# A change to a kernel

A Trainium2 kernel in raw Bass. Each change is traced through the code before it is run; then its result is given, and at the end why.

## The inputs

From the reference program:

~~~python
kernel_name = 'mk_cond_seq_d2_seqx_r4_9a159a'
~~~

The reference program's inputs, by name, type and shape:

~~~text
x: float32 [64, 64, 256]
cond_1024: float32 [64, 256]
mask_BxS_bf0: bool [64, 64]
L0_cond_Wqkv: float32 [256, 768]
L0_cond_Wproj: float32 [256, 256]
L0_cond_bproj: float32 [256]
L0_cond_W1: float32 [256, 1024]
L0_cond_b1: float32 [1024]
L0_cond_W2: float32 [1024, 256]
L0_cond_b2: float32 [256]
L0_cond_g1: float32 [256]
L0_cond_be1: float32 [256]
L0_cond_g2: float32 [256]
L0_cond_be2: float32 [256]
L0_cond_Wada: float32 [256, 1536]
L0_cond_bada: float32 [1536]
L1_cond_w_adaln1: float32 [512, 256]
L1_cond_b_adaln1: float32 [512]
L1_cond_w_adaln2: float32 [512, 256]
L1_cond_b_adaln2: float32 [512]
L1_cond_wq: float32 [256, 256]
L1_cond_bq: float32 [256]
L1_cond_wk: float32 [256, 256]
L1_cond_bk: float32 [256]
L1_cond_wv: float32 [256, 256]
L1_cond_bv: float32 [256]
L1_cond_wo: float32 [256, 256]
L1_cond_bo: float32 [256]
L1_cond_w1: float32 [1024, 256]
L1_cond_b1: float32 [1024]
L1_cond_w2: float32 [256, 1024]
L1_cond_b2: float32 [256]
~~~

## The kernel

This version passes the check below. Parts that the changes do not touch are left out, as marked.

~~~python
from contextlib import ExitStack
import numpy as np
import concourse.bass as bass
from concourse import mybir
F32 = mybir.dt.float32
F32R = mybir.dt.float32r
BF16 = mybir.dt.bfloat16
U8 = mybir.dt.uint8
ALU = mybir.AluOpType
ACT = mybir.ActivationFunctionType
AX = mybir.AxisListType
P = 128
NSEQ, S, D = 64, 64, 256
H, HD = 16, 16
MLP = 1024
BS = 8
NB = NSEQ // BS
BT = BS * S
NT = BT // P
KT = D // P
MC = MLP // P
PAIRS = P // (2 * HD)
PP = H // 4
VW = 4 * HD + 2
OT0 = 384
PARTS = (range(0, NT - 1), range(NT - 1, NT))
EPS = 1e-5
MASKED = -1e30
SCALE = HD ** -0.5
GROUP = 2
COLS = {}
for _name, _n in (("g1", 2), ("be1", 2), ("g2", 2), ("be2", 2), ("bada_sc_a", 2), ("bada_sh_a", 2),
                  ("bada_sc_m", 2), ("bada_sh_m", 2), ("b1_0", 8), ("sc1_1", 2), ("sh1_1", 2),
                  ("sc2_1", 2), ("sh2_1", 2), ("bq", 2), ("bk", 2), ("bv", 2), ("b1_1", 8),
# ... lines 35 to 41 stand in the diff
        self.before_attn, self.before_mlp, self.late = before_attn, before_mlp, late
def even_step(i):
    return Step((2 * i - 1, 0, i), (2 * i - 2, 1, i - 2), (2 * i, 1, i - 1), (1, i - 2), (0, i - 1))
def odd_step(i, last=False):
    nxt = (2 * i + 1, 1, i) if last else (2 * i + 1, 0, i + 1)
    return Step((2 * i, 1, i - 1), (2 * i - 1, 0, i), nxt, (0, i), (1, i - 2), late=last)
def schedule(eng, step):
    step(Step((0, 0, 0), None, (1, 0, 1)))
    step(Step((1, 0, 1), (0, 0, 0), (2, 1, 0), (0, 0), None, late=True))
# ... lines 51 to 58 left out
def wait(eng, sem, value):
    if isinstance(value, int) and value <= 0:
        return
    eng.wait_ge(sem, value)
def build(nc, a, out):
    with ExitStack() as ctx:
        def sb(name, shape, dt=F32):
            return ctx.enter_context(nc.sbuf_tensor(name, shape, dt))
        def sem(name):
            return ctx.enter_context(nc.semaphore(name))
        def sems(name):
            return [sem(f"{name}_l0"), sem(f"{name}_l1")]
        ident = sb("ident", [P, P])
        causal = sb("causal", [P, S], BF16)
# ... lines 73 to 79 stand in the diff
        mod_add = sb("mod_add", [P, 2, 2, KT, NSEQ])
        carrier = sb("carrier", [P, 1])
        gelu_carrier = sb("gelu_carrier", [P, 1])
        bk_par = sb("bk_par", [P, 2])
        half_neg = sb("half_neg", [P, NT])
        condT = sb("condT", [P, KT, NSEQ])
# ... lines 86 to 92 stand in the diff
        xm = [sb(f"xm_{part}", [P, KT, BT], F32R) for part in ("hi", "lo")]
        gate_bias = sb("gate_bias", [P, 2, D])
        gate_a = sb("gate_a", [P, NT, D])
        stats_a_buf = sb("stats_a", [P, NT, 6])
# ... lines 97 to 99 left out
        qexp = sb("qexp", [P, KT, BS, PAIRS, S])
        kpar = sb("kpar", [P, KT, 2, BT])
        vals = sb("vals", [P, BS, PP, VW])
        probs = sb("probs", [P, 4, H // 2 * S])
        probsT = sb("probsT", [P, 2, H // 2 * S])
# ... lines 105 to 111 stand in the diff
        gate_m = sb("gate_m", [P, NT, D])
        stats_m = sb("stats_m", [P, NT, 6])
        mv_m = sb("mv_m", [P, NT, 2])
        ve_m = sb("ve_m", [P, NT])
        rstd_m = sb("rstd_m", [P, NT])
        hid = sb("hid", [P, MC, BT])
        gated_m = sb("gated_m", [P, 2, D])
# ... lines 119 to 127 stand in the diff
            return x_in[1 if isinstance(b, int) and b == 1 else l]
        def attn_to(l, b):
            return x_attn[0 if isinstance(b, int) and b == NB - 1 else l]
        def mlp_to(l, b):
            return x_in[1] if l == 0 else attn_to(l, b)
        bank_s = [ctx.enter_context(nc.psum_tensor(f"bank_s{i}", [P, 512], F32)) for i in range(2)]
        bank_t = [ctx.enter_context(nc.psum_tensor(f"bank_t{i}", [P, 512], F32)) for i in range(2)]
        bank_o = [ctx.enter_context(nc.psum_tensor(f"bank_o{i}", [P, 512], F32)) for i in range(2)]
        bank_l = [ctx.enter_context(nc.psum_tensor(f"bank_l{i}", [P, 512], F32)) for i in range(2)]
        q_bank, k_bank = (bank_t[0], bank_s[0]), (bank_t[1], bank_s[1])
# ... lines 138 to 143 stand in the diff
        bk_ready, pool_const = sem("bk_ready"), sem("pool_const")
        silu_ready, mods_done, gates_done, fold_done = sem("silu_ready"), sem("mods_done"), sem("gates_done"), sem("fold_done")
        tables_ready, gates_ready = sem("tables_ready"), sem("gates_ready")
        x_loaded, gate_a_loaded, gate_m_loaded = sem("x_loaded"), sem("gate_a_loaded"), sem("gate_m_loaded")
        pad_loaded, pad_ready = sem("pad_loaded"), sem("pad_ready")
        stored = sem("stored")
        stats_done_a, var_done_a, rstd_done_a, xn_done_a = sem("stats_done_a"), sem("var_done_a"), sem("rstd_done_a"), sem("xn_done_a")
# ... lines 151 to 156 stand in the diff
        v_act, v_dve = sem("v_by_act"), sem("v_by_dve")
# ... lines 158 to 163 stand in the diff
        proj_gated = sem("proj_gated")
        proj_read = [proj_gated, attn_out[1]]
        bias_a, bias_m = sem("gated_bias_a"), sem("gated_bias_m")
        stats_done_m, aggr_done_m, var_done_m, rstd_done_m, xn_done_m = sem("stats_done_m"), sem("aggr_done_m"), sem("var_done_m"), sem("rstd_done_m"), sem("xn_done_m")
        xnT_done_m, mod_mul_m, mod_add_m = sem("xnT_done_m"), sem("mod_mul_m"), sem("mod_add_m")
        up_done, gelu_done, down_done = sem("up_done"), sem("gelu_done"), sem("down_done")
        res_m_ready, mlp_out = sems("res_m_ready"), sems("mlp_out")
        down_gated = sem("down_gated")
# ... lines 172 to 175 left out
        def col(name, k=0):
            at = COLS[name][0] + k
# ... lines 178 to 182 left out
        def _(sp):
            def load_x(b):
                sp.dma_start(attn_in(0, b)[:, :, :], x_v[b]).then_inc(x_loaded, 16)
            def load_gate(which, dst, b, loaded):
                for s in range(2):
                    src = gate_v[which, b, s]
                    sp.dma_start(dst[s * S:(s + 1) * S, :, :], src.unsqueeze(0).to_broadcast([S, NT, D])).then_inc(loaded, 8 * 2)
            def load_pad(at):
                sp.dma_start(pad_u8[:, :], a["pad"][bass.ds(at, BT)].unsqueeze(0).to_broadcast([P, BT])).then_inc(pad_loaded, 16)
            def load_stage(stages, name, loaded):
                for k in range(KT):
                    sp.dma_start(stages[k], a[name][k * P:(k + 1) * P, :]).then_inc(loaded, 16)
            wada_v = a["wada"].rearrange("(k p) n -> p k n", p=P)
            sp.dma_start(condT[:, :, :], a["condT"].rearrange("(k p) n -> p k n", p=P)).then_inc(cond_loaded, 16)
            load_x(0)
            sp.dma_start(wada[:, :, 0:2 * D], wada_v[:, :, 0:2 * D]).then_inc(wada_a_loaded, 16)
            sp.dma_start(cols[:, :], a["cols"]).then_inc(cols_loaded, 16)
            sp.dma_start(ident[:, :], a["ident"]).then_inc(ident_loaded, 16)
            load_stage(stage_wqkv[0], "wqkv0", wqkv_loaded[0])
# ... lines 202 to 211 stand in the diff
            load_stage(stage_w1[0], "w1_0", w1_loaded[0])
            load_stage(stage_wqkv[1], "wqkv1", wqkv_loaded[1])
            sp.wait_ge(gates_ready, 2)
            sp.dma_start(gate_dram.rearrange("g s d -> s g d"), gates[:, :, :]).then_inc(stored, 16)
            sp.wait_ge(stored, 16)
# ... lines 217 to 222 stand in the diff
            load_stage(stage_w1[1], "w1_1", w1_loaded[1])
            def step(st):
                if st.attn:
                    _, l, b = st.attn
                    more = not (isinstance(b, int) and b == NB - 1)
                if st.mlp:
                    _, lm, bm = st.mlp
                    if lm == 1:
                        if not st.attn:
                            for t in range(NT):
                                sp.wait_ge(mlp_out[1], NT * bm + t + 1)
                                sp.dma_start(out_v[bm][:, t, :], attn_to(1, bm)[:, t, :]).then_inc(stored, 16)
                            return
                        wait(sp, mlp_out[1], NT * (bm + 1))
                        sp.dma_start(out_v[bm], attn_to(1, bm)[:, :, :]).then_inc(stored, 16)
                if st.attn and l == 0 and more:
                    wait(sp, attn_out[0], NT * (b + 1))
# ... lines 240 to 244 left out
                if st.attn and l == 1 and more:
                    wait(sp, pad_ready, b + 1)
                if st.mlp and lm == 0 and not (isinstance(bm, int) and bm == NB - 1):
                    wait(sp, down_gated, NT * (bm + 1))
# ... lines 249 to 252 left out
            sp.wait_ge(stored, 16 * (NB + NT))
        @block.tensor
        def _(pe):
            seen = set()
            def first_use(sem_, value=16):
                if sem_.name not in seen:
                    seen.add(sem_.name)
                    pe.wait_ge(sem_, value)
            def norm_transposes(n, xn_done, done, banks, free):
                for part, tiles in enumerate(PARTS):
                    wait(pe, xn_done, NT * n + tiles.stop)
                    for k in range(KT):
                        if part == 0:
                            free(k)
                        for t in tiles:
                            mm = pe.transpose(banks[k][:, t * P:(t + 1) * P], xn[:, t, k * P:(k + 1) * P], ident[:, :])
                        if part == 1:
                            mm.then_inc(done, 1)
            def split_products(out_, lhs, rhs, hi_ready=None, rest_ready=None):
                terms = ((0, 0), (1, 0), (0, 1))
                passes = [(k, w, x) for k in range(KT) for w, x in terms[:2]] + [(k, *terms[2]) for k in range(KT)]
                for i, (k, w, x) in enumerate(passes):
                    if hi_ready and x == 0 and w == 0:
                        wait(pe, hi_ready[0], hi_ready[1] + k + 1)
                    if rest_ready and i == 2 * KT:
                        wait(pe, *rest_ready)
                    mm = pe.matmul(out_, lhs(k, w, x), rhs(k, w, x), start=(i == 0), stop=(i == len(passes) - 1))
                return mm
            def transposes_a(n, after_step=None):
                def free(k):
                    if after_step is not None:
                        wait(pe, masked, BS * after_step + 7 + k)
# ... lines 285 to 292 left out
            def qkv(n, l, st_mlp):
# ... lines 294 to 296 left out
                for j in range(KT):
                    for c, bank in enumerate((q_bank[j], k_bank[j])):
                        at = c * D + j * P
# ... lines 300 to 303 left out
                for t in range(NT):
# ... lines 305 to 309 left out
                    split_products(v_at[t], lambda k, w, x: xm[x][:, k, t * P:(t + 1) * P], lambda k, w, x: wqkv[l][w][:, k, 2 * D:3 * D]).then_inc(v_done, 1)
            def scores(n, l, b, s):
# ... lines 312 to 316 left out
                if s >= 2:
                    wait(pe, masked, BS * n + s - 1)
                bank = bank_s[s % 2]
                for j in range(KT):
                    for u in range(2):
                        pp = 2 * j + u
                        mm = pe.matmul(bank[:, pp * P:(pp + 1) * P].rearrange("p (e k) -> p e k", e=2), qexp[:, j, s, 2 * u:2 * u + 2, :].rearrange("p a q -> p (a q)"),
                                       kpar[:, j, :, s * S:(s + 1) * S], start=True, stop=True)
                mm.then_inc(scores_done, 1)
            def probs_transposes(n, s):
                wait(pe, probs_ready, BS * n + s + 1)
# ... lines 328 to 330 left out
                else:
                    wait(pe, probsT_ready, BS * n + s - 1)
                for pp in range(PP):
                    mm = pe.transpose(bank_t[s % 2][:, pp * P:(pp + 1) * P], probs[:, s % 4, pp * P:(pp + 1) * P], ident[:, :])
                mm.then_inc(probsT_done, 1)
            def pv(n, l, s, before):
# ... lines 337 to 343 stand in the diff
                    elif before[0] is not None:
                        wait(pe, proj_read[before[0]], NT * (before[1] + 1))
                for pp in range(PP):
                    mm = pe.matmul(bank_o[s % 2][:, pp * VW:(pp + 1) * VW], probsT[:, s % 2, pp * P:(pp + 1) * P], vals[:, s, pp, :], start=True, stop=True)
                mm.then_inc(pv_done, 1)
            def attn_transpose(n, s):
# ... lines 350 to 360 stand in the diff
                if c == 0:
                    wait(pe, mod_mul_m, KT * (m + 1))
                if c >= 2:
                    wait(pe, gelu_done, MC * m + c - 1)
                split_products(bank_l[c % 2][:, :], lambda k, w, x: w1[l][w][:, k, c * P:(c + 1) * P], lambda k, w, x: xm[x][:, k, :],
                               *(((hi_done_m, KT * m), (lo_done_m, KT * (m + 1))) if c == 0 else ())).then_inc(up_done, 1)
            def down(m, l, b, t, first=0, end=MC, alone=False):
                first_use(w2_loaded[l])
                bank = bank_l[t % 2] if not alone else bank_s[t % 2]
# ... lines 370 to 375 left out
                for c in range(first, end):
                    if alone and t == 0:
                        wait(pe, gelu_done, MC * m + c + 1)
                    mm = pe.matmul(bank[:, 0:D], hid[:, c, t * P:(t + 1) * P], w2[l][:, c, :], start=(c == 0), stop=(c == MC - 1))
                if end == MC:
                    mm.then_inc(down_done, 1)
            def mods(bank, weights, vec):
                for i, w in enumerate(weights):
                    for j in range(KT):
                        for k in range(KT):
                            o0 = (i * KT + j) * NSEQ
                            mm = pe.matmul(bank[:, o0:o0 + NSEQ], w[:, k, j * P:(j + 1) * P], vec[:, k, :], start=(k == 0), stop=(k == KT - 1))
                mm.then_inc(mods_done, 1)
            def mods_m0_and_gates():
                pe.wait_ge(wada_loaded, 16)
                pe.wait_ge(tables_ready, 1)
                mods(bank_l[0], [wada[:, :, at * D:(at + 1) * D] for at in (4, 3)], siluT)
                for g, at in enumerate((2, 5)):
                    for k in range(KT):
                        mm = pe.matmul(bank_o[0][0:NSEQ, g * D:(g + 1) * D], siluT[:, k, :], wada[:, k, at * D:(at + 1) * D], start=(k == 0), stop=(k == KT - 1))
                mm.then_inc(gates_done, 1)
# ... lines 397 to 406 stand in the diff
            mods(bank_l[0], [wada[:, :, at * D:(at + 1) * D] for at in (1, 0)], siluT)
            pe.wait_ge(ident_loaded, 16)
            transposes_a(0)
            def step(st):
# ... lines 411 to 419 left out
                if st.mlp:
                    m, lm, bm = st.mlp
# ... lines 422 to 477 left out
                if st.mlp:
                    down(m, lm, bm, 3, 4, 6)
                for s in (6, 7):
                    attn_transpose(n, s)
                if st.late:
                    down(m, lm, bm, 3, 6, 7)
                    project(n, l, 3)
                    down(m, lm, bm, 3, 7, MC)
                else:
                    if st.mlp:
                        down(m, lm, bm, 3, 6, MC)
                    project(n, l, 3)
                if st.nxt and st.late:
# ... lines 491 to 497 stand in the diff
            def tile_stats(n, x, t, arrived, st_, done, aggr):
                wait(dve, *arrived)
                wait(dve, aggr, NT * n)
                dve.bn_stats(st_[:, t, :], x[:, t, :]).then_inc(done, 1)
            def variances(n, part, st_, mv, ve, done, aggr, var, read):
                tiles = PARTS[part]
# ... lines 504 to 509 left out
                dve.tensor_scalar(ve[:, tiles.start:tiles.stop], mv[:, tiles.start:tiles.stop, 1], EPS, None, ALU.add).then_inc(var, 1)
            def normalise(n, part, x, mv, rstd, rstd_done, done):
                wait(dve, rstd_done, 2 * n + part + 1)
                for t in PARTS[part]:
                    dve.tensor_scalar(xn[:, t, :], x[:, t, :], mv[:, t, 0:1], rstd[:, t:t + 1], ALU.subtract, ALU.mult).then_inc(done, 1)
            def modulate(n, l, b, norm, banks, xnT_done, mul, add, last=None, soon=False):
# ... lines 516 to 523 left out
                def plus(k):
# ... lines 525 to 527 left out
                    dve.tensor_tensor(tmp, tmp, term, ALU.add).then_inc(add, 1)
# ... lines 529 to 535 left out
            def rest(n, hi, lo):
                for k in range(KT):
                    wait(dve, hi, KT * n + k + 1)
                    dve.tensor_tensor(xm[1][:, k, :], tmp_mod[:, k, :], xm[0][:, k, :].bitcast(F32), ALU.subtract).then_inc(lo, 1)
            def weights_rest(stages, w, hi, lo):
                for k in range(KT):
                    dve.wait_ge(hi, k + 1)
                    dve.tensor_tensor(w[1][:, k, :], stages[k], w[0][:, k, :].bitcast(F32), ALU.subtract).then_inc(lo, 1)
            def tile_stats_a(n, l, b, t):
                arrived = (x_loaded, 16 * (b + 1)) if l == 0 else (mlp_out[0], NT * b + t + 1)
                tile_stats(n, attn_in(l, b), t, arrived, stats_a_buf, stats_done_a, aggr_done_a)
# ... lines 547 to 559 left out
            def tile_stats_m(m, l, b, t):
                tile_stats(m, attn_to(l, b), t, (attn_out[l], NT * b + t + 1), stats_m, stats_done_m, aggr_done_m)
# ... lines 562 to 567 left out
            def queries(n, l, j):
                wait(dve, qk_done, 4 * n + 2 * j + 1)
                wait(dve, scores_done, BS * n)
# ... lines 571 to 586 left out
            def values(n, t):
                wait(dve, v_done, NT * n + max(t + 1, 2))
                wait(dve, pv_done, BS * n)
# ... lines 590 to 593 left out
            def pad_mask(n, b):
                wait(dve, pad_loaded, 16 * (b + 1))
                wait(dve, masked, BS * n)
                dve.tensor_scalar(pad_bf[:, :], pad_u8[:, :], MASKED, None, ALU.mult).then_inc(pad_ready, 1)
            def shift(n, l, b, s):
                at = probs[:, s % 4, :].rearrange("p (g k) -> p g k", k=S)
# ... lines 600 to 602 left out
                wait(dve, scores_done, BS * n + s + 1)
                wait(dve, probsT_done, BS * n + s - 3)
                dve.tensor_tensor(at, bank_s[s % 2][:, :].rearrange("p (g k) -> p g k", k=S), mask.unsqueeze(1).to_broadcast([P, H // 2, S]), ALU.add).then_inc(masked, 1)
                wait(dve, masked, BS * n + s + 1)
                dve.tensor_reduce(row_max[:, s % 2, :], at, AX.X, ALU.max).then_inc(max_done, 1)
                wait(dve, max_done, BS * n + s + 1)
                dve.tensor_tensor(at, at, row_max[:, s % 2, :].unsqueeze(2).to_broadcast([P, H // 2, S]), ALU.subtract).then_inc(shifted, 1)
            def divide(n, s):
                bank = bank_o[s % 2][:, 0:PP * VW].rearrange("p (a w) -> p a w", a=PP)
                wait(dve, pv_done, BS * n + s + 1)
                dve.reciprocal(recip[:, s % 2, :, :], bank[:, :, 4 * HD:4 * HD + 2]).then_inc(recip_done, 1)
                wait(dve, recip_done, BS * n + s + 1)
                wait(dve, attn_nT_done, BS * n + s - 1)
                for b in range(2):
# ... lines 617 to 622 stand in the diff
                    wait(dve, gate_a_loaded, 32 * (b + 1))
                    dve.tensor_tensor(gated_a[:, t % 2, :], bank_o[0][:, 0:D], gate_a[:, t, :], ALU.mult).then_inc(proj_gated, 1)
                    wait(dve, proj_gated, NT * b + t + 1)
                    src = gated_a[:, t % 2, :]
                else:
                    src = bank_o[0][:, 0:D]
                wait(dve, res_a_ready[l], NT * b + t + 1)
                if isinstance(n, int) and n == 1:
                    dve.tensor_tensor(src, src, attn_in(l, b)[:, t, :], ALU.add).then_inc(block1_ready, 1)
# ... lines 632 to 638 left out
                dve.tensor_tensor(attn_to(l, b)[:, t, :], src, attn_in(l, b)[:, t, :], ALU.add).then_inc(attn_out[l], 1)
            def take_place(t):
                dve.wait_ge(block1_ready, t + 1)
                dve.wait_ge(mlp_out[0], t + 1)
                dve.tensor_copy(x_attn[0][:, t, :], gated_a[:, t % 2, :]).then_inc(attn_out[0], 1)
            def add_down(m, l, b, t, banks=bank_l):
                wait(dve, down_done, NT * m + t + 1)
                if l == 0:
                    wait(dve, gate_m_loaded, 32 * (b + 1))
                    dve.tensor_tensor(gated_m[:, t % 2, :], banks[t % 2][:, 0:D], gate_m[:, t, :], ALU.mult).then_inc(down_gated, 1)
                    wait(dve, down_gated, NT * b + t + 1)
                    src = gated_m[:, t % 2, :]
                    if isinstance(b, int) and b == 0:
                        dve.wait_ge(block1_ready, t + 1)
                    else:
                        wait(dve, attn_out[1], NT * (b - 1) + t + 1)
                else:
                    src = banks[t % 2][:, 0:D]
                wait(dve, res_m_ready[l], NT * b + t + 1)
                dve.tensor_tensor(mlp_to(l, b)[:, t, :], src, attn_to(l, b)[:, t, :], ALU.add).then_inc(mlp_out[l], 1)
            dve.wait_ge(setup_exp, 1)
            dve.tensor_scalar(siluT[:, :, :], siluT[:, :, :], 1.0, None, ALU.add).then_inc(setup_dve, 1)
# ... lines 661 to 667 left out
            for i, name in enumerate(("bada_sc_a", "bada_sc_m", "sc1_1", "sc2_1")):
                at = COLS[name][0]
                dve.tensor_scalar(col1[:, 2 * i:2 * i + 2], cols[:, at:at + 2], 1.0, None, ALU.add).then_inc(setup_dve, 1)
            def table_l0(norm, g, be, sh):
                earlier = 6 + 4 * norm
                for k in range(KT):
                    sc_ps = bank_l[0][:, k * NSEQ:(k + 1) * NSEQ]
                    one = col1[:, 2 * norm + k:2 * norm + k + 1]
                    dve.tensor_scalar(mod_mul[:, 0, norm, k, :], sc_ps, one, col(g, k), ALU.add, ALU.mult).then_inc(setup_dve, 1)
                    dve.tensor_scalar(table_tmp[:, k, :], sc_ps, one, col(be, k), ALU.add, ALU.mult).then_inc(setup_dve, 1)
                for k in range(KT):
                    sh_ps = bank_l[0][:, (KT + k) * NSEQ:(KT + k + 1) * NSEQ]
                    dve.wait_ge(setup_dve, earlier + 2 * k + 2)
                    i = dve.scalar_tensor_tensor(out=mod_add[:, 0, norm, k, :], in0=sh_ps, scalar=col(sh, k), in1=table_tmp[:, k, :], op0=ALU.add, op1=ALU.add)
                i.then_inc(tables_ready, 1)
            def table_m0_and_gates():
                dve.wait_ge(mods_done, 2)
# ... lines 685 to 693 stand in the diff
                    for k in range(KT):
                        sc_ps = bank_l[1][:, (2 * norm * KT + k) * NSEQ:(2 * norm * KT + k + 1) * NSEQ]
                        sh_ps = bank_l[1][:, ((2 * norm + 1) * KT + k) * NSEQ:((2 * norm + 1) * KT + k + 1) * NSEQ]
                        dve.tensor_scalar(mod_mul[:, 1, norm, k, :], sc_ps, col1[:, 4 + 2 * norm + k:5 + 2 * norm + k], None, ALU.add)
# ... lines 698 to 703 stand in the diff
            dve.wait_ge(mods_done, 1)
            table_l0(0, "g1", "be1", "bada_sh_a")
            dve.wait_ge(tables_ready, 1)
            modulate_a(0, 0, 0, soon=True)
            dve.wait_ge(const_loaded, 16)
            rest(0, hi_done_a, lo_done_a)
            def step(st):
                m = None
                if st.mlp:
                    m, lm, bm = st.mlp
                if not st.attn:
                    normalise_mlp(m, lm, bm, m)
# ... lines 716 to 730 left out
                if st.mlp:
                    modulate(m, lm, bm, 1, bank_l, xnT_done_m, mod_mul_m, mod_add_m, (lo_done_a, KT * (n + 1)))
# ... lines 733 to 735 left out
                    values(n, t)
                shift(n, l, b, 0)
                shift(n, l, b, 1)
                if isinstance(n, int) and n == 0:
# ... lines 740 to 745 stand in the diff
                        variances_m(n, 0)
                    add_projection(n, l, b, t)
                    if not both_first:
                        tile_stats_m(n, l, b, t)
                    if t == 3 and st.late:
                        normalise_a(*st.nxt, m, (0,))
                    if t == 3 and not st.late:
                        variances_m(n, 1)
                    if st.mlp and t > 0:
                        add_down(m, lm, bm, t)
                        if st.late:
                            tile_stats_a(*st.nxt, t)
                            if t == 3:
                                variances_a(st.nxt[0], 1)
                        if both_first:
                            take_place(t)
                            tile_stats_m(n, l, b, t)
                for g in range(1, BS // 2):
# ... lines 764 to 766 left out
                        shift(n, l, b, 2 * g + 1)
                    divide(n, 2 * g - 2)
                    divide(n, 2 * g - 1)
                    if g == 1 or (g == 2 and not st.mlp):
# ... lines 771 to 783 stand in the diff
                        pad_mask(st.nxt[0], st.nxt[2])
                    if g == 3 and st.nxt and not st.late:
                        normalise_a(*st.nxt, m if st.mlp else -1)
                    add_tiles(g - 1)
                if st.nxt and not st.late:
                    modulate_a(*st.nxt, m)
                divide(n, 6)
                divide(n, 7)
                if st.nxt and not st.late:
                    rest(st.nxt[0], hi_done_a, lo_done_a)
                add_tiles(3)
                if st.late:
# ... lines 796 to 801 left out
        def _(act):
            def queries(n, l, j):
                wait(act, qk_done, 4 * n + 2 * j + 1)
                wait(act, scores_done, BS * n)
                for pr in (0, 1, 2):
                    r = slice(32 * pr, 32 * pr + 32)
                    bias = 0.0 if l == 0 else cols[r, COLS["bq"][0] + j:COLS["bq"][0] + j + 1]
                    act.activation(qexp[r, j, :, pr, :], q_bank[j][r, :].rearrange("p (s q) -> p s q", q=S), ACT.Identity, bias=bias).then_inc(q_act, 1)
# ... lines 810 to 814 left out
            def values(n, t):
                wait(act, v_done, NT * n + max(t + 1, 2))
                wait(act, pv_done, BS * n)
                src = v_at[t][0:S, :].rearrange("p (a b e d) -> p a b e d", a=PP, b=2, e=2)
                for e in range(2):
                    dst = vals[e * S:(e + 1) * S, 2 * t, :, 0:4 * HD].rearrange("p a (b e d) -> p a b e d", b=2, e=2)
                    act.activation(dst[:, :, :, e, :], src[:, :, :, e, :], ACT.Copy).then_inc(v_act, 1)
            def exps(n, s):
                wait(act, shifted, BS * n + s + 1)
                act.activation(probs[:, s % 4, :], probs[:, s % 4, :], ACT.Exp, scale=SCALE).then_inc(probs_ready, 1)
            def read_probsT(n, s):
                wait(act, probsT_done, BS * n + s + 1)
                wait(act, pv_done, BS * n + s - 1)
                act.activation(probsT[:, s % 2, :], bank_t[s % 2][:, :], ACT.Copy).then_inc(probsT_ready, 1)
            def read_attnT(n, s):
# ... lines 830 to 836 stand in the diff
            def gelu(m, l, c):
                wait(act, up_done, MC * m + c + 1)
                if c == 0 and isinstance(m, int) and m == 0:
                    act.wait_ge(w1_lo[0], KT)
# ... lines 841 to 844 left out
                act.activation(hid[:, c, :], bank_l[c % 2][:, :], ACT.Gelu, bias=col(f"b1_{l}", c)).then_inc(gelu_done, 1)
            def modulated_hi(n, add, hi, read=None):
                if read:
                    wait(act, *read)
                for k in range(KT):
                    wait(act, add, KT * n + k + 1)
                    act.activation(xm[0][:, k, :], tmp_mod[:, k, :], ACT.Copy).then_inc(hi, 1)
            def weights_hi(stages, w, loaded, hi):
                act.wait_ge(loaded, 16 * KT)
                for k in range(KT):
                    act.activation(w[0][:, k, :], stages[k], ACT.Copy).then_inc(hi, 1)
            act.wait_ge(cond_loaded, 16)
            act.activation(siluT[:, :, :], condT[:, :, :], ACT.Exp, scale=-1.0).then_inc(setup_exp, 1)
            act.wait_ge(cols_loaded, 16)
# ... lines 859 to 867 stand in the diff
                if not st.attn:
                    load_gelu()
                    modulated_hi(m, mod_add_m, hi_done_m)
                    for c in range(MC):
                        gelu(m, lm, c)
# ... lines 873 to 914 left out
        def _(pool):
            def rstd(n, part, ve, out_, var, xn_done, done):
                at = slice(PARTS[part].start, PARTS[part].stop)
                wait(pool, var, 2 * n + part + 1)
                wait(pool, xn_done, NT * n)
                pool.tensor_tensor(out_[:, at], ve[:, at], half_neg[:, at], ALU.pow).then_inc(done, 1)
            def rstd_attn(n, part):
                rstd(n, part, ve_a, rstd_a, var_done_a, xn_done_a, rstd_done_a)
            def rstd_mlp(m, part):
                rstd(m, part, ve_m, rstd_m, var_done_m, xn_done_m, rstd_done_m)
            def residual(l, b, kind, xn_done, count):
# ... lines 926 to 929 left out
                wait(pool, xn_done, count)
                for t in range(NT):
                    if l == 0:
# ... lines 933 to 938 stand in the diff
            for part in range(2):
                rstd_attn(0, part)
# ... lines 941 to 953 stand in the diff
                if st.attn:
                    if isinstance(st.attn[0], int) and st.attn[0] == 2:
                        pool.wait_ge(tables_ready, 4)
                    residual(st.attn[1], st.attn[2], "a", xn_done_a, NT * (st.attn[0] + 1))
                if st.mlp:
                    residual(lm, bm, "m", xn_done_m, NT * (m + 1))
                first = st.attn and isinstance(st.attn[0], int) and st.attn[0] == 0
                if st.nxt and not st.late:
                    for part in range(2):
                        rstd_attn(st.nxt[0], part)
# ... lines 964 to 978 left out
def kernel(**inputs):
# ... lines 980 to 982 left out
    L0 = {k[8:]: x for k, x in v.items() if k.startswith("L0_cond_")}
    L1 = {k[8:]: x for k, x in v.items() if k.startswith("L1_cond_")}
    f32 = np.float32
    even = (np.arange(P) // HD % 2 == 0).astype(f32)
    bada, ad1, ad2 = L0["bada"].reshape(6, D), L1["b_adaln1"].reshape(2, D), L1["b_adaln2"].reshape(2, D)
    vectors = {
        "g1": L0["g1"], "be1": L0["be1"], "g2": L0["g2"], "be2": L0["be2"],
        "bada_sc_a": bada[1], "bada_sh_a": bada[0], "bada_sc_m": bada[4], "bada_sh_m": bada[3], "b1_0": L0["b1"],
        "sc1_1": ad1[0], "sh1_1": ad1[1], "sc2_1": ad2[0], "sh2_1": ad2[1],
        "bq": L1["bq"], "bk": L1["bk"], "bv": by_pair_parity(L1["bv"]), "b1_1": L1["b1"],
        "even": even, "odd": np.where(even > 0, f32(0), f32(1)),
    }
    bf16 = mybir.dt.np(BF16)
    q, k = np.arange(P)[:, None] % S, np.arange(S)[None, :]
    arrays = {
        "x": v["x"].reshape(NSEQ * S, D),
# ... lines 999 to 1005 stand in the diff
        "wad1": L1["w_adaln1"].T, "wad2": L1["w_adaln2"].T,
        "wqkv0": L0["Wqkv"], "wqkv1": np.concatenate([L1["wq"].T, L1["wk"].T, L1["wv"].T], axis=1),
        "wproj0": by_pair_parity(L0["Wproj"]), "wproj1": by_pair_parity(L1["wo"].T),
        "w1_0": L0["W1"], "w1_1": L1["w1"].T,
        "w2_0": L0["W2"], "w2_1": L1["w2"].T,
    }
    arrays = {k_: np.ascontiguousarray(x) for k_, x in arrays.items()}
    nc = bacc.Bacc("TRN2", target_bir_lowering=False, num_devices=1)
    aps = {k_: nc.dram_tensor(f"in_{k_}", x.shape, mybir.dt.from_np(x.dtype), kind="ExternalInput").ap() for k_, x in arrays.items()}
    out = nc.dram_tensor("out", (NSEQ * S, D), F32, kind="ExternalOutput").ap()
# ... lines 1016 to 1018 left out
~~~

## The check

Each version is built for the chip and then run in the instruction-level simulator with its race detector on. The run must end, and the outputs must be finite and agree with the reference within bounds. A version can fail by a data race, a semaphore race, a deadlock, NaN or inf, wrong values, a read of memory that it has not written, or a refusal by the build. The simulator fills memory that was never written with NaN and refuses most reads of bytes that still belong to an earlier tile.

## Change 1, to the kernel above

~~~diff
--- before.py
+++ after.py
@@ -35,7 +35,7 @@
                   ("even", 1), ("odd", 1)):
     COLS[_name] = (sum(n for _, n in COLS.values()), _n)
 NCOLS = sum(n for _, n in COLS.values())
-ROWS = ("bproj_0", "bproj_1", "b2_0", "b2_1", "bada_gt_a", "bada_gt_m")
+ROWS = ("bproj_0", "bproj_1", "b2_0", "b2_1")
 class Step:
     def __init__(self, attn, mlp, nxt, before_attn=None, before_mlp=None, late=False):
         self.attn, self.mlp, self.nxt = attn, mlp, nxt
@@ -73,7 +73,7 @@
         cols = sb("cols", [P, NCOLS])
         rows = sb("rows", [P, len(ROWS), D])
         wqkv = [[sb(f"wqkv{l}_{part}", [P, KT, 3 * D], F32R) for part in ("hi", "lo")] for l in range(2)]
-        wproj = [sb(f"wproj{l}", [P, KT, D]) for l in range(2)]
+        wproj = [[sb(f"wproj{l}_{part}", [P, KT, D], F32R) for part in ("hi", "lo")] for l in range(2)]
         w1 = [[sb(f"w1_{l}_{part}", [P, KT, MLP], F32R) for part in ("hi", "lo")] for l in range(2)]
         w2 = [sb(f"w2_{l}", [P, MC, D]) for l in range(2)]
         mod_mul = sb("mod_mul", [P, 2, 2, KT, NSEQ])
@@ -86,7 +86,6 @@
         siluT = sb("siluT", [P, KT, NSEQ])
         table_tmp = sb("table_tmp", [P, KT, NSEQ])
         col1 = sb("col1", [P, 8])
-        gates = sb("gates", [NSEQ, 2, D])
         x_in = [sb("x_in", [P, NT, D]), sb("x_mid", [P, NT, D])]
         x_attn = [sb(f"x_attn{l}", [P, NT, D]) for l in range(2)]
         xn = sb("xn", [P, NT, D])
@@ -105,7 +104,7 @@
         row_max = sb("row_max", [P, 2, H // 2])
         recip = sb("recip", [P, 2, PP, 2])
         attn_n = sb("attn_n", [P, 2, PP, 2, HD])
-        attnT = sb("attnT", [P, KT, BT])
+        attnT = [sb(f"attnT_{part}", [P, KT, BT], F32R) for part in ("hi", "lo")]
         gated_a = sb("gated_a", [P, 2, D])
         pad_u8 = sb("pad_u8", [P, BT], U8)
         pad_bf = sb("pad_bf", [P, BT], BF16)
@@ -119,9 +118,12 @@
         tmp_mod = sb("tmp_mod", [P, 2, BT])
         wada = hid[:, 0:6, :].rearrange("p a b -> p (a b)").rearrange("p (k n) -> p k n", k=KT)
         wad1 = probsT[:, :, :].rearrange("p k n -> p (k n)").rearrange("p (k n) -> p k n", k=KT)
-        wad2 = attnT[:, :, :].rearrange("p k n -> p (k n)").rearrange("p (k n) -> p k n", k=KT)
+        wad2 = x_attn[0][:, :, :].rearrange("p t d -> p (t d)").rearrange("p (k n) -> p k n", k=KT)
+        bada_gates, gates = gated_a[0:NSEQ, :, :], gated_m[0:NSEQ, :, :]
         stage_wqkv = [[x_in[1][:, :, :].rearrange("p t d -> p (t d)")[:, 0:3 * D], x_attn[1][:, :, :].rearrange("p t d -> p (t d)")[:, 0:3 * D]],
                       [hid[:, 4:7, :].rearrange("p a b -> p (a b)")[:, k * 3 * D:(k + 1) * 3 * D] for k in range(KT)]]
+        stage_wproj = [[hid[:, 7, k * D:(k + 1) * D] for k in range(KT)],
+                       [x[:, NT - 1, :] for x in (x_in[1], x_attn[1])]]
         stage_w1 = [[hid[:, 2 * k:2 * k + 2, :].rearrange("p a b -> p (a b)") for k in range(KT)],
                     [hid[:, 0:2, :].rearrange("p a b -> p (a b)"), x_attn[1][:, :, :].rearrange("p t d -> p (t d)")]]
         def attn_in(l, b):
@@ -138,6 +140,7 @@
         v_at = (bank_o[1][:, 0:D], bank_o[1][:, D:2 * D], bank_t[0][:, 0:D], bank_t[1][:, 0:D])
         gate_dram = nc.dram_tensor("gate_table", [2, NSEQ, D], F32, kind="Internal").ap()
         ident_loaded, const_loaded, cond_loaded, cols_loaded = sem("ident_loaded"), sem("const_loaded"), sem("cond_loaded"), sem("cols_loaded")
+        bada_loaded = sem("bada_loaded")
         rows_loaded, wada_a_loaded, wada_loaded, wad1_loaded = sem("rows_loaded"), sem("wada_a_loaded"), sem("wada_loaded"), sem("wad1_loaded")
         wqkv_loaded, wproj_loaded, w1_loaded, w2_loaded = sems("wqkv_loaded"), sems("wproj_loaded"), sems("w1_loaded"), sems("w2_loaded")
         zeroed, setup_dve, setup_exp = sem("zeroed"), sem("setup_dve"), sem("setup_exp")
@@ -151,6 +154,7 @@
         aggr_done_a = sem("aggr_done_a")
         xnT_done_a, mod_mul_a, mod_add_a = sem("xnT_done_a"), sem("mod_mul_a"), sem("mod_add_a")
         hi_done_a, lo_done_a, hi_done_m, lo_done_m = sem("hi_done_a"), sem("lo_done_a"), sem("hi_done_m"), sem("lo_done_m")
+        wproj_hi, wproj_lo = sems("wproj_hi"), sems("wproj_lo")
         wqkv_hi, wqkv_lo, w1_hi, w1_lo = sems("wqkv_hi"), sems("wqkv_lo"), sems("w1_hi"), sems("w1_lo")
         qk_done, v_done = sem("qk_done"), sem("v_done")
         q_act, q_dve, k_act, k_dve = sem("q_by_act"), sem("q_by_dve"), sem("k_by_act"), sem("k_by_dve")
@@ -158,6 +162,7 @@
         scores_done, masked, max_done, shifted, probs_ready = sem("scores_done"), sem("masked"), sem("max_done"), sem("shifted"), sem("probs_ready")
         probsT_done, probsT_ready, pv_done, recip_done = sem("probsT_done"), sem("probsT_ready"), sem("pv_done"), sem("recip_done")
         attn_n_ready, attn_nT_done, attnT_ready = sem("attn_n_ready"), sem("attn_nT_done"), sem("attnT_ready")
+        attnT_rest = sem("attnT_rest")
         proj_done = sem("proj_done")
         res_a_ready, attn_out = sems("res_a_ready"), sems("attn_out")
         block1_ready = sem("block1_ready")
@@ -202,10 +207,11 @@
             sp.dma_start(wada[:, :, 2 * D:], wada_v[:, :, 2 * D:]).then_inc(wada_loaded, 16)
             sp.dma_start(causal[:, :], a["causal"]).then_inc(const_loaded, 16)
             sp.dma_start(rows[:, :, :], a["rows"].unsqueeze(0).to_broadcast([P, len(ROWS), D])).then_inc(rows_loaded, 16)
+            sp.dma_start(bada_gates, a["bada_gates"].unsqueeze(0).to_broadcast([NSEQ, 2, D])).then_inc(bada_loaded, 16)
             sp.dma_start(wad1, a["wad1"].rearrange("(k p) n -> p k n", p=P)).then_inc(wad1_loaded, 16)
             sp.dma_start(wad2, a["wad2"].rearrange("(k p) n -> p k n", p=P)).then_inc(wad1_loaded, 16)
             for l in range(2):
-                sp.dma_start(wproj[l][:, :, :], a[f"wproj{l}"].rearrange("(k p) n -> p k n", p=P)).then_inc(wproj_loaded[l], 16)
+                load_stage(stage_wproj[l], f"wproj{l}", wproj_loaded[l])
                 sp.dma_start(w2[l][:, :, :], a[f"w2_{l}"].rearrange("(k p) n -> p k n", p=P)).then_inc(w2_loaded[l], 16)
             sp.wait_ge(mods_done, 2)
             sp.wait_ge(gates_done, 1)
@@ -217,6 +223,7 @@
             load_gate(0, gate_a, 0, gate_a_loaded)
             load_gate(1, gate_m, 0, gate_m_loaded)
             sp.wait_ge(wqkv_lo[0], KT)
+            sp.wait_ge(wproj_lo[1], KT)
             load_x(1)
             load_pad(0)
             sp.wait_ge(w1_lo[0], KT)
@@ -337,7 +344,7 @@
                 if isinstance(n, int) and n == 0 and s == 0:
                     pe.wait_ge(gates_ready, 2)
                 wait(pe, probsT_ready, BS * n + s + 1)
-                wait(pe, attnT_ready, BS * n + s - 1)
+                wait(pe, attnT_rest, BS * n + s - 1)
                 if s % 2 == 0:
                     if s >= 2:
                         wait(pe, proj_read[l], NT * before[2] + s // 2)
@@ -350,11 +357,11 @@
                 wait(pe, attn_n_ready, 16 * n + 2 * s + 2)
                 pe.transpose(bank_o[s % 2][:, OT0:OT0 + P], attn_n[:, s % 2, :, :, :].rearrange("p a e d -> p (a e d)"), ident[:, :]).then_inc(attn_nT_done, 1)
             def project(n, l, t):
-                first_use(wproj_loaded[l])
+                first_use(wproj_hi[l], KT)
+                first_use(wproj_lo[l], KT)
                 wait(pe, attnT_ready, BS * n + 2 * t + 2)
-                for k in range(KT):
-                    mm = pe.matmul(bank_o[0][:, 0:D], attnT[:, k, t * P:(t + 1) * P], wproj[l][:, k, :], start=(k == 0), stop=(k == KT - 1))
-                mm.then_inc(proj_done, 1)
+                split_products(bank_o[0][:, 0:D], lambda k, w, x: attnT[x][:, k, t * P:(t + 1) * P], lambda k, w, x: wproj[l][w][:, k, :],
+                               rest_ready=(attnT_rest, BS * n + 2 * t + 2)).then_inc(proj_done, 1)
             def up(m, l, c):
                 first_use(w1_hi[l], KT)
                 first_use(w1_lo[l], KT)
@@ -397,10 +404,12 @@
             def mods_l1_and_fold():
                 pe.wait_ge(wad1_loaded, 32)
                 mods(bank_l[1], [w[:, :, h * D:(h + 1) * D] for w in (wad1, wad2) for h in range(2)], condT)
-                first_use(wproj_loaded[1])
+                first_use(wproj_hi[1], KT)
+                first_use(wproj_lo[1], KT)
                 pe.wait_ge(tables_ready, 2)
-                for k in range(KT):
-                    mm = pe.matmul(bank_l[0][:, 0:D], bv_wide[:, k, :], wproj[1][:, k, :], start=(k == 0), stop=(k == KT - 1))
+                for part in range(2):
+                    for k in range(KT):
+                        mm = pe.matmul(bank_l[0][:, 0:D], bv_wide[:, k, :], wproj[1][part][:, k, :].bitcast(F32), start=(part == k == 0), stop=(part == 1 and k == KT - 1))
                 mm.then_inc(fold_done, 1)
             pe.wait_ge(silu_ready, 1)
             pe.wait_ge(wada_a_loaded, 16)
@@ -491,7 +500,7 @@
                     transposes_a(st.nxt[0], after_step=n)
             bv_wide = cols[:, COLS["bv"][0]:COLS["bv"][0] + KT].unsqueeze(2).to_broadcast([P, KT, P])
             pe.wait_ge(cols_loaded, 16)
-            pe.wait_ge(zeroed, 3)
+            pe.wait_ge(zeroed, 4)
             schedule(pe, step)
         @block.vector
         def _(dve):
@@ -617,6 +626,12 @@
                     r = slice(b * S, (b + 1) * S)
                     src = bank[r, :, b * 2 * HD:(b + 1) * 2 * HD].rearrange("p a (e d) -> p a e d", e=2)
                     dve.tensor_tensor(attn_n[r, s % 2, :, :, :], src, recip[r, s % 2, :, :].unsqueeze(3).to_broadcast([S, PP, 2, HD]), ALU.mult).then_inc(attn_n_ready, 1)
+            def rest_attnT(n, s):
+                wait(dve, attnT_ready, BS * n + s + 1)
+                if s == 0:
+                    wait(dve, proj_done, NT * n)
+                at = attnT[0][:, :, s * S:(s + 1) * S]
+                dve.tensor_tensor(attnT[1][:, :, s * S:(s + 1) * S], bank_o[s % 2][:, OT0:OT0 + P].rearrange("p (k q) -> p k q", k=KT), at.bitcast(F32), ALU.subtract).then_inc(attnT_rest, 1)
             def add_projection(n, l, b, t):
                 wait(dve, proj_done, NT * n + t + 1)
                 if l == 0:
@@ -685,9 +700,9 @@
                 dve.wait_ge(tables_ready, 1)
                 table_l0(1, "g2", "be2", "bada_sh_m")
                 dve.wait_ge(gates_done, 1)
-                dve.wait_ge(rows_loaded, 16)
-                for g, name in enumerate(("bada_gt_a", "bada_gt_m")):
-                    dve.tensor_tensor(gates[:, g, :], bank_o[0][0:NSEQ, g * D:(g + 1) * D], rows[0:NSEQ, ROWS.index(name), :], ALU.add).then_inc(gates_ready, 1)
+                dve.wait_ge(bada_loaded, 16)
+                for g in range(2):
+                    dve.tensor_tensor(gates[:, g, :], bank_o[0][0:NSEQ, g * D:(g + 1) * D], bada_gates[:, g, :], ALU.add).then_inc(gates_ready, 1)
             def tables_l1_and_fold():
                 dve.wait_ge(mods_done, 3)
                 for norm, sh in enumerate(("sh1_1", "sh2_1")):
@@ -698,6 +713,7 @@
                         i = dve.tensor_scalar(mod_add[:, 1, norm, k, :], sh_ps, col(sh, k), None, ALU.add)
                 i.then_inc(tables_ready, 1)
                 dve.wait_ge(fold_done, 1)
+                dve.wait_ge(rows_loaded, 16)
                 dve.tensor_tensor(row("bproj_1"), bank_l[0][:, 0:D], row("bproj_1"), ALU.add).then_inc(tables_ready, 1)
             weights_rest(stage_wqkv[0], wqkv[0], wqkv_hi[0], wqkv_lo[0])
             dve.wait_ge(setup_dve, 6)
@@ -740,6 +756,15 @@
                     tables_l1_and_fold()
                 def add_tiles(t):
                     both_first = st.mlp and lm == l == 0
+                    for s in (2 * t, 2 * t + 1):
+                        rest_attnT(n, s)
+                    if st.mlp and t == 1:
+                        add_down(m, lm, bm, 0)
+                        if st.late:
+                            tile_stats_a(*st.nxt, 0)
+                        if lm == l == 0:
+                            take_place(0)
+                            tile_stats_m(n, l, b, 0)
                     if t == 3:
                         if st.late:
                             variances_a(st.nxt[0], 0)
@@ -771,13 +796,6 @@
                         shift(n, l, b, 2 * g + 2)
                     if g < 3 and not st.mlp:
                         shift(n, l, b, 2 * g + 3)
-                    if st.mlp and g == 2:
-                        add_down(m, lm, bm, 0)
-                        if st.late:
-                            tile_stats_a(*st.nxt, 0)
-                        if lm == l == 0:
-                            take_place(0)
-                            tile_stats_m(n, l, b, 0)
                     if g == 2 and st.nxt and not st.late:
                         stats_a(*st.nxt)
                     if g == 3 and st.nxt and st.nxt[1] == 1:
@@ -830,7 +848,7 @@
                 wait(act, attn_nT_done, BS * n + s + 1)
                 if s == 0:
                     wait(act, proj_done, NT * n)
-                act.activation(attnT[:, :, s * S:(s + 1) * S], bank_o[s % 2][:, OT0:OT0 + P].rearrange("p (k q) -> p k q", k=KT), ACT.Copy).then_inc(attnT_ready, 1)
+                act.activation(attnT[0][:, :, s * S:(s + 1) * S], bank_o[s % 2][:, OT0:OT0 + P].rearrange("p (k q) -> p k q", k=KT), ACT.Copy).then_inc(attnT_ready, 1)
             def load_gelu():
                 act.wait_ge(pool_const, 1)
                 act.activation(gelu_carrier[:, :], half_neg[:, 0:1], ACT.Gelu)
@@ -859,9 +877,11 @@
             for e, name in enumerate(("even", "odd")):
                 act.activation(bk_par[:, e:e + 1], col("bk"), ACT.Identity, scale=col(name)).then_inc(bk_ready, 1)
             weights_hi(stage_wqkv[0], wqkv[0], wqkv_loaded[0], wqkv_hi[0])
+            for l in (1, 0):
+                weights_hi(stage_wproj[l], wproj[l], wproj_loaded[l], wproj_hi[l])
             modulated_hi(0, mod_add_a, hi_done_a)
             act.wait_ge(bk_ready, 2)
-            act.wait_ge(zeroed, 3)
+            act.wait_ge(zeroed, 4)
             def step(st):
                 if st.mlp:
                     m, lm, bm = st.mlp
@@ -933,6 +953,10 @@
                         pool.tensor_tensor(gate_bias[:, t % 2, :], gate[:, t, :], bias, ALU.mult).then_inc(gated, 1)
                         wait(pool, gated, NT * b + t + 1)
                     pool.tensor_tensor(x[:, t, :], x[:, t, :], gate_bias[:, t % 2, :] if l == 0 else bias, ALU.add).then_inc(ready[l], 1)
+            def weights_rest(stages, w, hi, lo):
+                for k in range(KT):
+                    pool.wait_ge(hi, k + 1)
+                    pool.tensor_tensor(w[1][:, k, :], stages[k], w[0][:, k, :].bitcast(F32), ALU.subtract).then_inc(lo, 1)
             pool.memset(half_neg[:, :], -0.5).then_inc(pool_const, 1)
             pool.memset(vals[:, :, :, :], 0.0).then_inc(zeroed, 1)
             pool.wait_ge(pool_const, 1)
@@ -941,13 +965,11 @@
             pool.memset(qexp[:, :, :, :, :], 0.0).then_inc(zeroed, 1)
             pool.wait_ge(zeroed, 2)
             for e in range(2):
-                i = pool.memset(vals[e * S:(e + 1) * S, :, :, 4 * HD + e:4 * HD + e + 1], 1.0)
-            i.then_inc(zeroed, 1)
+                pool.memset(vals[e * S:(e + 1) * S, :, :, 4 * HD + e:4 * HD + e + 1], 1.0).then_inc(zeroed, 1)
+            pool.wait_ge(zeroed, 4)
+            for l in (1, 0):
+                weights_rest(stage_wproj[l], wproj[l], wproj_hi[l], wproj_lo[l])
             pool.wait_ge(rows_loaded, 16)
-            def weights_rest(stages, w, hi, lo):
-                for k in range(KT):
-                    pool.wait_ge(hi, k + 1)
-                    pool.tensor_tensor(w[1][:, k, :], stages[k], w[0][:, k, :].bitcast(F32), ALU.subtract).then_inc(lo, 1)
             def step(st):
                 if st.mlp:
                     m, lm, bm = st.mlp
@@ -999,7 +1021,8 @@
         "pad": v["mask_BxS_bf0"].reshape(-1),
         "condT": v["cond_1024"].T,
         "cols": np.concatenate([layer_columns(vectors[name]) for name in COLS], axis=1),
-        "rows": np.stack([L0["bproj"], L1["bo"], L0["b2"], L1["b2"], bada[2], bada[5]]),
+        "rows": np.stack([L0["bproj"], L1["bo"], L0["b2"], L1["b2"]]),
+        "bada_gates": np.stack([bada[2], bada[5]]),
         "ident": np.eye(P, dtype=f32),
         "causal": np.where(k <= q, 0.0, MASKED).astype(bf16),
         "wada": L0["Wada"],
~~~

### Trace

1. Hunks in order.
 - ROWS falls from 6 to 4.
 - wproj becomes hi/lo F32R.
 - `gates` becomes `gated_m[0:NSEQ]`. attnT becomes hi/lo F32R. wad2 moves to x_attn[0], bada_gates to gated_a, and stage_wproj goes into hid[:,7] and tile 3 of x_in[1]/x_attn[1].
 - New semaphores: bada_loaded, wproj_hi/lo, attnT_rest.
 - SP gains the bada load, staged wproj loads and a wait on wproj_lo[1].
 - pv waits attnT_rest; project uses split_products; the fold sums two parts.
 - zeroed waits go from 3 to 4.
 - DVE gains rest_attnT, reads bada_gates, waits rows_loaded before the fold add, and moves add_down(0) into add_tiles(1).
 - ACT gains weights_hi for wproj and writes attnT[0].
 - Pool gains weights_rest for wproj, and its two ones-memsets each increment.
 - Host arrays follow.

2. Space, in bytes per partition. Small constants, cols and rows: 512+128+192+4096 = 4928. wqkv 24576, wproj 8192, w1 32768, w2 16384: 86848. mod tables 4096, tiny tensors 32, condT/siluT/table_tmp/col1 1568: 92544. x_in, x_attn and xn 20480, xm 8192, gate_bias and gate_a 6144, norm statistics 160: 127520. qexp 16384, kpar 8192, vals 8448, probs 8192, probsT 4096: 172832. row_max and recip 128, attn_n 1024, attnT 8192, gated_a 2048, pads 1536: 185760. gate_m 4096, statistics 160, hid 16384, gated_m 2048, tmp_mod 4096: 212544. This takes unseen mv_a/ve_a/rstd_a like the mlp ones. The Trainium skill's SBUF page leaves about 208 KiB = 212992. The margin is a few hundred bytes; rounding the few tiny tensors to 32 would cost about 160. It fits.

3. Staging overlap. stage_wqkv[0] takes elements 0..767 of x_in[1] and x_attn[1]; stage_wproj[1] takes tile 3, elements 768..1023: disjoint. load_x(1) overwrites x_in[1] after `sp.wait_ge(wproj_lo[1], KT)`. stage_w1[1] overwrites x_attn[1] later in the same SP stream. stage_wproj[0] is in hid[:,7], outside wada (0:6), stage_w1[0] (0:4) and stage_wqkv[1] (4:7). The first gelu into hid[:,7] follows an up_done, which PE issues after the step-0 projects that required wproj_lo[0].

4. Is wad2 overwritten early? x_attn[0] is first written by add_projection(0,0,0,t). DVE has by then run tables_l1_and_fold with `dve.wait_ge(mods_done, 3)`, and the mods read wad2. Closed.

5. bada_gates in gated_a: DMA, bada_loaded 16, DVE read. The first gated_a write waits proj_done, and project follows pv's `pe.wait_ge(gates_ready, 2)`. `gates` in gated_m is stored by DMA, SP waits stored 16, and only then loads gate_m; add_down writes gated_m only after gate_m_loaded 32. Both hold.

6. Counts. weights_hi waits 16*KT = 32, and load_stage gives 2×16. Hi and lo each reach 2. zeroed: vals 1, qexp 2, ones 3 and 4, so waiting for 4 is reachable. Pool waits for wproj_hi, which ACT raises from loads alone; ACT's wait for zeroed comes afterwards, so startup forms no circle. Any DVE wait on zeroed is left out.

7. Operands. rest_attnT has one PSUM input, one SBUF input and an SBUF F32R output; shapes are [128,2,64] on all. split_products takes F32R on both sides. The fold bitcasts to F32 against F32 bv_wide. These suit their engines.

8. Reuse of attnT. ACT at s=0 waits proj_done NT*n, and each project ends after its wait on attnT_rest, so the DVE reads and the PE reads of the previous trip are finished. attnT[1] at s=0 has the same wait. Sound.

9. bank_o and pv. pv(s) waits attnT_rest BS*n+s-1. For n=0, s=2 that is 1, meaning rest 0 has read bank_o[0]. For s=7 it is 6, covering rest 5 on bank_o[1]. pv is guarded against the new reader.

10. bank_o[0] and project: is it guarded too? For n=0, t=0 PE does `wait(pe, attnT_ready, BS * n + 2 * t + 2)`, value 2, which is ACT's increments. Then split_products runs six passes: (k0,w0,x0), (k0,w1,x0), (k1,w0,x0), (k1,w1,x0), then the two x=1 passes. `rest_ready` is waited for only at `i == 2 * KT`, so i=4. Passes 0 to 3 write bank_o[0][:,0:256] with no wait on attnT_rest.

11. Meanwhile rest_attnT(0,0) reads `bank_o[s % 2][:, OT0:OT0 + P]` = bank_o[0][:,384:512]. It starts from attnT_ready 1. After ACT's second increment, PE may run passes 0..3 while this DVE read is pending or running. The columns are disjoint but the bank and all four quadrants are the same. The PSUM page of the Trainium skill says a TensorE write and a VectorE read there collide even on disjoint columns.

12. Does some other wait order the pair? pv(2) waits attnT_rest 1, but it also waits proj_read count 1, the product of project(0), so it comes after project(0). For t=3, pv(7) gives only 6, while the read in question is rest 6, count 8n+7. attn_transpose(7) waits attn_n_ready 16n+16, from divide(7). DVE issues divide(7), possibly `rest(st.nxt[0], ...)`, and only then add_tiles(3) with rest_attnT(6). So no DVE increment seen by PE before pass 0 covers rest 6. The extra `rest` work can even delay DVE beyond ACT's read. project is printed whole, so no hidden wait sits inside it; late down pieces depend on DVE work issued earlier than rest 6.

13. Values: the hi passes use attnT[0], ready by then, and the x=1 passes follow attnT_rest. Numbers are meant to be right; only the bank access is loose.

14. Moved add_down(0): it now follows rest_attnT(2) and (3), needing attnT_ready 8n+4. A circle would need PE to place down(2) before attn_transpose(3); those PE lines are left out, so this stays undecided.

15. Ranking: the unordered pair of step 10 exists in every projection, starting with project(0,0,0) against rest_attnT(0,0), ahead of any mlp work where step 14 matters. The forecast is a PSUM bank conflict on bank_o[0] between PE's first hi passes and DVE's residue read.

Verdict before the run: it fails with a data race (chance of passing: 14 in 100).

### Result

The version failed with a data race.

~~~text
PsumBankConflict: PSUM bank conflict (core 0): DVE READ(bank_o0) and the earlier PE WRITE(bank_o0) both use PSUM bank 4, partitions 0-31, and nothing orders them: the earlier instruction is PE instruction #142 and engine DVE is only synchronized with PE instructions through #138.
Prior Instruction I-362 :  PE Matmult out=[dt.float32@bank_o0_set:[[512, 128], [1, 256]]] in=[dt.float32r@wproj0_lo_set+256:[[512, 128], [1, 256]], dt.float32r@attnT_hi_set+512:[[1024, 128], [1, 128]]] start_tensor_calc=False stop_tensor_calc=False tile_size=(128, 128) tile_position=(0, 0) 
Current Instruction I-3519 : DVE TensorTensor wait:S[attnT_ready]>=1 out=[dt.float32r@attnT_lo_set:[[1024, 128], [512, 2], [1, 64]]] in=[dt.float32@bank_o0_set+384:[[512, 128], [1, 128]], dt.float32@attnT_hi_set:[[1024, 128], [512, 2], [1, 64]]] op=AluOpType.subtract  update:S[attnT_rest]++1
~~~

## Trying a fix

Step 10's fault: the message pairs PE instruction #142, the k=1 `wproj0_lo` times `attnT_hi` pass, with `rest_attnT` reading `bank_o0_set+384`; DVE is synchronized only through #138. `project` must wait for `attnT_rest` before pass 0, since every pass writes that bank.

~~~diff
--- before.py
+++ after.py
@@ -361,6 +361,6 @@
                 first_use(wproj_lo[l], KT)
                 wait(pe, attnT_ready, BS * n + 2 * t + 2)
-                split_products(bank_o[0][:, 0:D], lambda k, w, x: attnT[x][:, k, t * P:(t + 1) * P], lambda k, w, x: wproj[l][w][:, k, :],
-                               rest_ready=(attnT_rest, BS * n + 2 * t + 2)).then_inc(proj_done, 1)
+                wait(pe, attnT_rest, BS * n + 2 * t + 2)
+                split_products(bank_o[0][:, 0:D], lambda k, w, x: attnT[x][:, k, t * P:(t + 1) * P], lambda k, w, x: wproj[l][w][:, k, :]).then_inc(proj_done, 1)
             def up(m, l, c):
                 first_use(w1_hi[l], KT)
~~~

For tile t the wait covers residue reads 2t and 2t+1, so all six passes follow both. The failing version already waited for the same count before its fifth pass, so moving it earlier adds no circle: neither residue depends on this projection. Space and counts stay as they were. The remaining risk is a hidden fault, mainly the moved `add_down` of tile 0, whose order against left-out PE lines cannot be read. Chance of passing: 84 in 100.

The patched version passed the check.

In the passing run the simulator's check reported no unordered pair; the patched version was not run on a chip. The fault is cured, with more order than needed: count `BS * n + 2 * t + 2` also awaits residue 2t+1, which reads bank_o[1]. What is given up is the overlap of the first four passes with that read. Hi/lo splitting and staging stay.

## Why change 1 failed

The rule is on the Trainium skill's PSUM page: a TensorE write and a VectorE read in one bank and quadrant collide even at disjoint columns.

Before the change ACT alone read the transposed columns, and `wait(pe, attnT_ready, BS * n + 2 * t + 2)` covered it.

By that page a chip is harmed if the accesses overlap: an error is raised and readers mostly get wrong data (not run).

The trace in hindsight. The forecast was right. Steps 10 to 12 decided it and hold: four hi passes ahead of the `attnT_rest` wait, the shared bank, and no other wait covering the read. The pair is the one that step 15 ranked first. Its "in every projection" goes further than the message, which shows the pair for tile 0 alone; for tiles 1 and 2 it rests on left-out PE lines. Recounting step 2 gives 212544 bytes again, and a build that reached the simulator settles the space doubt. Step 12's "late down pieces depend on DVE work issued earlier than rest 6" rests partly on left-out waits in `down`. Step 14's circle over the moved `add_down` was left open. The patched version keeps that placement and ran to the end, which settles it in the simulator.

To carry over. When a change adds a second engine's read of a PSUM bank, check that the next matmul into the same quadrants of that bank is ordered after the new read from its first pass on, by a wait of its own or by an earlier one. A wait placed mid-accumulation for an operand does not order the passes before it against the read, even where the columns are disjoint.
